# A change to a kernel

A Trainium2 kernel in raw Bass for eight cores. Each change is traced through the code before it is run; then its result is given, and at the end why.

## The inputs

From the reference program:

~~~python
kernel_name = 'mk_seq_postln_d1_jaxref_1024_4a6212'
def setup_inputs(seed: int = 0):
    np.random.seed(seed)
    _w = jnp.asarray
    def _L0_attn_setup():
        import jax, jax.numpy as jnp
        import numpy as np
        import math
        D_MODEL = 1024
        EMB = 1024
        key = jax.random.key(seed)
        ks = jax.random.split(key, 9)
        s = 1.0 / math.sqrt(EMB)
        x = jax.random.normal(ks[0], (4, 2048, EMB), dtype=jnp.float32)
        W1 = jax.random.uniform(ks[1], (EMB, EMB), minval=-s, maxval=s)
        b1 = jax.random.uniform(ks[2], (EMB,), minval=-s, maxval=s)
        W2 = jax.random.uniform(ks[3], (EMB, EMB), minval=-s, maxval=s)
        b2 = jax.random.uniform(ks[4], (EMB,), minval=-s, maxval=s)
        W3 = jax.random.uniform(ks[5], (EMB, EMB), minval=-s, maxval=s)
        b3 = jax.random.uniform(ks[6], (EMB,), minval=-s, maxval=s)
        W4 = jax.random.uniform(ks[7], (EMB, EMB), minval=-s, maxval=s)
        b4 = jax.random.uniform(ks[8], (EMB,), minval=-s, maxval=s)
        return {'x': x, 'W1': W1, 'b1': b1, 'W2': W2, 'b2': b2, 'W3': W3, 'b3': b3, 'W4': W4, 'b4': b4}
    _L0_attn_in = _L0_attn_setup()
    def _L0_ffn_setup():
        import jax, jax.numpy as jnp
        import numpy as np
        EPS = 1e-08
        key = jax.random.key(seed)
        kx, kw = jax.random.split(key)
        x = jax.random.normal(kx, (8, 4096, 1024), dtype=jnp.float32)
        weight = jax.random.normal(kw, (1024, 1024), dtype=jnp.float32) * (1.0 / np.sqrt(1024))
        return {'x': x, 'weight': weight}
    _L0_ffn_in = _L0_ffn_setup()
    _d = {
        "L0_attn_x": _L0_attn_in["x"],
        "L0_attn_W1": _L0_attn_in["W1"],
        "L0_attn_b1": _L0_attn_in["b1"],
        "L0_attn_W2": _L0_attn_in["W2"],
        "L0_attn_b2": _L0_attn_in["b2"],
        "L0_attn_W3": _L0_attn_in["W3"],
        "L0_attn_b3": _L0_attn_in["b3"],
        "L0_attn_W4": _L0_attn_in["W4"],
        "L0_attn_b4": _L0_attn_in["b4"],
        "L0_ffn_weight": _L0_ffn_in["weight"],
    }
    _x0 = _d["L0_attn_x"]
    _d["L0_attn_x"] = jax.random.normal(jax.random.fold_in(jax.random.key(seed), 1), (16, 4096, 1024), dtype=_x0.dtype)
    del _x0
    return _d
~~~

## The kernel

This version passes the check below. Parts that the changes do not touch are left out, as marked.

~~~python
import numpy as np
import ml_dtypes
from contextlib import ExitStack
import concourse.bass as bass
import concourse.mybir as mybir
from concourse.bass_utils import run_bass_kernel_spmd
from concourse.alu_op_type import AluOpType
F32 = mybir.dt.float32
BF16 = mybir.dt.bfloat16
FP8 = mybir.dt.float8e4
AX = mybir.AxisListType.X
AF = mybir.ActivationFunctionType
ADD, SUB, MUL = AluOpType.add, AluOpType.subtract, AluOpType.mult
MAXO, MINO = AluOpType.max, AluOpType.min
C1 = float(3 << 22)
NEG_BIG = -3.0e38
INV32 = 0.03125
INV127 = float(np.float32(1.0) / np.float32(127.0))
INVN = float(np.float32(1.0) / np.float32(1048576.0))
EPS_LN = 1e-5
EPS_Q = 1e-8
B, S, D = 2, 4096, 1024
NTB, TBW = 8, 512
NST = 32
NPG = 128
def build_nc():
    nc = bass.Bass("TRN2", target_bir_lowering=False)
    def ext(name, shape, dt=F32):
        return nc.dram_tensor(name, shape, dt, kind="ExternalInput").ap()
    def scratch(name, shape, dt):
        return nc.dram_tensor(name, shape, dt, kind="Internal").ap()
# ... lines 32 to 38 left out
    out = nc.dram_tensor("out", [B * S, D], F32, kind="ExternalOutput").ap()
    qts = scratch("qts", [B * 8 * 128, S], BF16)
    abh = scratch("abh", [128, 8 * D], BF16)
    wvh = scratch("wvh", [128, 8 * D], BF16)
    boh = scratch("boh", [128, D], F32)
    ctx = ExitStack()
    with ctx:
        def sem(name):
            return ctx.enter_context(nc.semaphore(name))
        def sems(name, n):
            return [sem("%s%d" % (name, i)) for i in range(n)]
        def sb(name, shape, dt=F32, c=ctx):
            return c.enter_context(nc.sbuf_tensor(name, shape, dt))
        const_ld = sem("const_ld")
        w12_ld, w2b_ld = sems("w12_ld", 4), sems("w2b_ld", 4)
        w3_ld, w4_ld = sem("w3_ld"), sem("w4_ld")
        x_ld = sems("x_ld", 8)
        wt_ld = sems("wt_ld", 2)
        a_st, wv_st, bo_st = sem("a_st"), sem("wv_st"), sem("bo_st")
        a_ld, wv_ld, bo_ld = sem("a_ld"), sem("wv_ld"), sem("bo_ld")
        q_st = sems("q_st", 8)
        qt_ld, res_ld = sems("qt_ld", 2), sems("res_ld", 2)
        pt_ld, aqt_ld = sems("pt_ld", 4), sem("aqt_ld")
        o_st = sems("o_st", 2)
        fold_mm, foldv_mm = sem("fold_mm"), sem("foldv_mm")
        bias_mm, wmean_mm = sem("bias_mm"), sem("wmean_mm")
        p_mm, s_mm, pv_mm, ffn_mm = sem("p_mm"), sem("s_mm"), sem("pv_mm"), sem("ffn_mm")
        v_step = sem("v_step")
        vecs_dv, c_dv, bo_dv = sem("vecs_dv"), sem("c_dv"), sem("bo_dv")
        fodd_ev = sem("fodd_ev")
        wrow_dv, wq_dv = sem("wrow_dv"), sem("wq_dv")
        v_ev, s_ev, negm_dv = sem("v_ev"), sem("s_ev"), sem("negm_dv")
        bn1_dv, nmr_dv, aq_dv = sem("bn1_dv"), sem("nmr_dv"), sem("aq_dv")
        o_ev, f_ev, bn2_dv, out_dv = (sem("o_ev"), sem("f_ev"), sem("bn2_dv"),
                                      sem("out_dv"))
        q_ev = sem("q_ev")
        a_step = sem("a_step")
        fold_ev, foldv_ev, u_ac, wabs_ac = (sem("fold_ev"), sem("foldv_ev"),
                                            sem("u_ac"), sem("wabs_ac"))
        rstd1_ac, x1_ac, exp_ac, rstd2_ac = (sem("rstd1_ac"), sem("x1_ac"),
                                             sem("exp_ac"), sem("rstd2_ac"))
        xT = sb("xT", [128, 8, S], BF16)
        wqT = sb("wqT", [128, 8, D], FP8)
        ub = sb("ub", [128, D])
        qtt = sb("qtt", [128, 2, 8, 128], BF16)
        r2b = [sb("r2b%d" % i, [128, D]) for i in range(2)]
        aqb = sb("aqb", [128, D], BF16)
        aqT = sb("aqT", [128, 8, 128], BF16)
# ... lines 87 to 89 left out
        cb = sb("cb", [128, 8])
# ... lines 91 to 98 left out
        VP = sb("VP", [128, NST, D], BF16)
        with ExitStack() as c1:
            A = sb("A", [128, 8, D], BF16, c1)
            Wv = sb("Wv", [128, 8, D], BF16, c1)
            bob = sb("bob", [128, D], F32, c1)
        with ExitStack() as c2:
            scor = sb("scor", [128, S], F32, c2)
            Pb = sb("Pb", [128, S], BF16, c2)
            PT = sb("PT", [128, NST, 128], BF16, c2)
            attn = sb("attn", [128, D], F32, c2)
            x1b = [sb("x1_%d" % i, [128, D], F32, c2) for i in range(2)]
        ps = ctx.enter_context(nc.psum_tensor("ps", [128, 8, TBW], F32))
        QTr = [VP[:, 4 * r:4 * r + 4, :].rearrange("p a (z t) -> p (a z) t", z=2)
               for r in range(4)]
        b2rep = aqT
        b3rep = aqb[:].rearrange("p (c m) -> p c m", c=8)
        def tensor(e):
            for p in range(4):
                e.wait_ge(w12_ld[p], 32)
                for eb in range(8):
# ... lines 119 to 122 left out
                    if p == 3:
                        mm.then_inc(fold_mm, 1)
            for p in range(4):
                e.wait_ge(w2b_ld[p], 16)
                for eb in range(8):
                    if p == 0 and eb % 2 == 0:
                        e.wait_ge(fold_ev, eb // 2 + 1)
                    elif p == 0:
                        e.wait_ge(fodd_ev, eb // 2 + 1)
                    for c in (2 * p, 2 * p + 1):
                        mm = e.matmul(ps[:, eb, :], w1s[:, c, eb * 128:(eb + 1) * 128],
# ... lines 134 to 143 left out
            for c in range(8):
                mm = e.matmul(ps[:, 4, 8:9], b2rep[:, c, :], b1b[:, c:c + 1],
                              start=(c == 0), stop=(c == 7))
            mm.then_inc(bias_mm, 1)
            for h in range(2):
                if h == 0:
                    e.wait_ge(fodd_ev, 7)
                else:
                    e.wait_ge(fold_ev, 8)
                for c in range(8):
                    mm = e.matmul(ps[:, 5 + h, :], b2rep[:, c, :],
                                  w1s[:, c, h * TBW:(h + 1) * TBW],
                                  start=(c == 0), stop=(c == 7))
                mm.then_inc(bias_mm, 1)
            e.wait_ge(fold_ev, 8)
            e.wait_ge(fodd_ev, 8)
            def proj_q(b, k):
                if k == 0 and b > 0:
                    e.wait_ge(a_ld, 16)
                    e.wait_ge(s_ev, b * NST * 4)
                e.wait_ge(x_ld[k], 16 * (b + 1))
                for fb in range(8):
                    n = b * 64 + k * 8 + fb
                    if n >= 4:
                        e.wait_ge(q_ev, n - 3)
                    for c in range(8):
                        mm = e.matmul(ps[:, n % 4, :], A[:, c, fb * 128:(fb + 1) * 128],
                                      xT[:, c, k * TBW:(k + 1) * TBW],
                                      start=(c == 0), stop=(c == 7))
                    mm.then_inc(p_mm, 1)
            def proj_v(b, k):
                for t4 in range(4):
                    for h in range(2):
                        n = b * 64 + k * 8 + t4 * 2 + h
                        if n - b * 64 < 4:
                            e.wait_ge(q_ev, n + 61)
                        else:
                            e.wait_ge(v_ev, n - 3)
                        t0 = k * TBW + t4 * 128
                        for c in range(8):
                            mm = e.matmul(ps[:, n % 4, :], xT[:, c, t0:t0 + 128],
                                          Wv[:, c, h * TBW:(h + 1) * TBW],
                                          start=(c == 0), stop=(c == 7))
                        mm.then_inc(p_mm, 1)
            def scores(b, i, j):
                T = b * NST + i
# ... lines 190 to 195 left out
                for c in range(8):
                    mm = e.matmul(ps[:, j % 4, :], qtt[:, i % 2, c, :],
                                  xT[:, c, j * TBW:(j + 1) * TBW],
                                  start=(c == 0), stop=(c == 7))
                mm.then_inc(s_mm, 1)
            def ffn(F):
                e.wait_ge(aqt_ld, 16 * (F + 1))
                if F == 0:
                    e.wait_ge(wq_dv, 8)
                else:
                    e.wait_ge(f_ev, F)
                for h in range(2):
                    for c in range(8):
                        mm = e.matmul(ps[:, 6 + h, :], aqT[:, c, :],
                                      wqT[:, c, h * TBW:(h + 1) * TBW],
                                      start=(c == 0), stop=(c == 7))
                    mm.then_inc(ffn_mm, 1)
            def attend(E_):
                if E_ > 0:
                    e.wait_ge(o_ev, E_ * 2)
                for h in range(2):
                    for q in range(4):
                        if h == 0:
                            e.wait_ge(pt_ld[q], 16 * (E_ + 1))
                        for c in range(q * 8, q * 8 + 8):
                            mm = e.matmul(ps[:, 4 + h, :], PT[:, c, :],
                                          VP[:, c, h * TBW:(h + 1) * TBW],
                                          start=(c == 0), stop=(c == NST - 1))
                        mm.then_inc(pv_mm, 1)
            for b in range(B):
                for k in range(NTB):
                    if b == 0 or k >= 2:
                        proj_q(b, k)
                if b == 0:
                    e.wait_ge(w3_ld, 16)
                    e.wait_ge(w4_ld, 16)
                    e.wait_ge(c_dv, 1)
                    e.wait_ge(u_ac, 2)
                    for n in range(16):
                        if n >= 4:
                            e.wait_ge(foldv_ev, n - 3)
                        eb, h = n // 2, n % 2
                        for c in range(8):
                            mm = e.matmul(ps[:, 4 + n % 4, :],
                                          w3s[:, c, eb * 128:(eb + 1) * 128],
                                          w4s[:, c, h * TBW:(h + 1) * TBW],
                                          start=(c == 0), stop=(c == 7))
                        mm.then_inc(foldv_mm, 1)
                    for h in range(2):
                        e.wait_ge(foldv_ev, 13 + h)
                        for c in range(8):
                            mm = e.matmul(ps[:, 4 + h, :], b3rep[:, c, :],
                                          w4s[:, c, h * TBW:(h + 1) * TBW],
                                          start=(c == 0), stop=(c == 7))
                        mm.then_inc(bias_mm, 1)
                    e.wait_ge(foldv_ev, 16)
                else:
                    e.wait_ge(wv_ld, 16)
                for k in range(NTB):
                    proj_v(b, k)
# ... lines 256 to 277 left out
        def vector(e):
            steps = [0]
            def step(ins):
                steps[0] += 1
                ins.then_inc(v_step, 1)
# ... lines 283 to 291 left out
            for n in range(1, 16, 2):
                e.wait_ge(fold_mm, n + 1)
                h, eb = n // 8, n % 8
                e.tensor_copy(out=A[:, eb, h * TBW:(h + 1) * TBW],
                              in_=ps[:, eb, :]).then_inc(fodd_ev, 1)
            e.wait_ge(bias_mm, 1)
            step(e.tensor_copy(out=dotb[:], in_=ps[:, 4, 8:9]))
            e.tensor_copy(out=cb[:], in_=ps[:, 4, 0:8]).then_inc(c_dv, 1)
            e.wait_ge(c_dv, 1)
            def q_out(k):
                for fb in range(8):
                    n = k * 8 + fb
                    if fb % 4 == 0 and k >= 4:
                        e.wait_ge(q_st[(k % 4) * 2 + fb // 4], 16)
                    e.wait_ge(p_mm, n + 1)
                    e.tensor_scalar(out=QTr[k % 4][:, fb, :], in0=ps[:, n % 4, :],
                                    scalar1=cb[:, fb:fb + 1], scalar2=None,
                                    op0=ADD).then_inc(q_ev, 1)
            def v_out(b, k):
                if k < 4:
                    e.wait_ge(q_st[2 * k], 32 * (b + 1))
                    e.wait_ge(q_st[2 * k + 1], 32 * (b + 1))
                for t4 in range(4):
                    for h in range(2):
                        n = k * 8 + t4 * 2 + h
                        e.wait_ge(p_mm, b * NPG + 64 + n + 1)
                        e.tensor_tensor(out=VP[:, k * 4 + t4, h * TBW:(h + 1) * TBW],
                                        in0=ps[:, n % 4, :],
                                        in1=bob[:, h * TBW:(h + 1) * TBW],
                                        op=ADD).then_inc(v_ev, 1)
            def w_quant(c):
                w = r2b[c % 2]
                e.wait_ge(wt_ld[c % 2], 16 * (4 + c // 2 + 1))
                step(e.tensor_scalar(out=w[:], in0=w[:], scalar1=rws[:], scalar2=1.0,
                                     op0=MUL, op1=MINO))
                e.wait_ge(v_step, steps[0])
                step(e.tensor_scalar(out=w[:], in0=w[:], scalar1=-1.0, scalar2=C1,
                                     op0=MAXO, op1=ADD))
                e.wait_ge(v_step, steps[0])
                e.tensor_scalar(out=wqT[:, c, :], in0=w[:], scalar1=-C1, scalar2=None,
                                op0=ADD, saturate=False).then_inc(wq_dv, 1)
            for b in range(B):
                if b == 0:
                    for k in range(NTB):
                        q_out(k)
                    for h in range(2):
                        e.wait_ge(bias_mm, 4 + h)
                        hs = slice(h * TBW, (h + 1) * TBW)
                        e.tensor_tensor(out=bob[:, hs], in0=ps[:, 4 + h, :],
                                        in1=bob[:, hs], op=ADD).then_inc(bo_dv, 1)
                    e.wait_ge(bo_dv, 2)
                else:
                    e.wait_ge(bo_ld, 16)
                for k in range(NTB):
                    v_out(b, k)
                    if b == 0 and k == 1:
                        e.wait_ge(wabs_ac, 8)
                        e.tensor_reduce(out=stats[:, 104:105], in_=stats[:, 96:104],
                                        axis=AX, op=ADD).then_inc(wrow_dv, 1)
                    if b == 0 and k == 2:
                        e.wait_ge(wmean_mm, 1)
# ... lines 353 to 360 left out
                for it in range(NST + 3):
                    T = b * NST + it
# ... lines 363 to 366 left out
                    def col(n, w=1):
                        return stats[:, n:n + w]
                    def scores_out(jp):
                        if jp == 0 and T > 0:
                            e.wait_ge(exp_ac, T)
                        e.wait_ge(s_mm, T * 8 + jp * 2 + 2)
                        e.tensor_scalar(
                            out=scor[:, jp * 1024:(jp + 1) * 1024],
                            in0=ps[:, (jp * 2) % 4:(jp * 2) % 4 + 2, :],
                            scalar1=1.0, scalar2=NEG_BIG, op0=MUL, op1=MAXO,
                            accum_out=col(s0 + jp)).then_inc(s_ev, 1)
# ... lines 378 to 387 left out
                    if has_q:
                        Q = T - 2
# ... lines 390 to 420 left out
                    if has_f:
                        F = T - 3
# ... lines 423 to 445 left out
                    if has_q:
                        Q = T - 2
# ... lines 448 to 460 left out
                    if has_f:
                        F = T - 3
# ... lines 463 to 475 left out
                    if has_e:
                        E_ = T - 1
# ... lines 478 to 496 left out
        def scalar(e):
            steps = [0]
            def step(ins):
                steps[0] += 1
                ins.then_inc(a_step, 1)
            for n in range(0, 16, 2):
                e.wait_ge(fold_mm, n + 1)
                h, eb = n // 8, n % 8
                e.activation(out=A[:, eb, h * TBW:(h + 1) * TBW], in_=ps[:, eb, :],
                             func=AF.Identity, bias=0.0, scale=1.0).then_inc(fold_ev, 1)
            for h in range(2):
                e.wait_ge(bias_mm, 2 + h)
                e.activation(out=ub[:, h * TBW:(h + 1) * TBW], in_=ps[:, 5 + h, :],
                             func=AF.Identity, bias=0.0, scale=1.0).then_inc(u_ac, 1)
            for n in range(16):
                e.wait_ge(foldv_mm, n + 1)
                eb, h = n // 2, n % 2
                e.activation(out=Wv[:, eb, h * TBW:(h + 1) * TBW], in_=ps[:, 4 + n % 4, :],
                             func=AF.Identity, bias=0.0, scale=1.0).then_inc(foldv_ev, 1)
            for c in range(8):
                e.wait_ge(wt_ld[c % 2], 16 * (c // 2 + 1))
# ... lines 518 to 522 left out
            def col(n):
                return stats[:, n:n + 1]
            def norm1(Q):
# ... lines 526 to 536 left out
                e.activation(out=x1b[Q % 2][:], in_=attn[:], func=AF.Identity,
                             scale=col(s2 + 28), bias=col(s2 + 29)).then_inc(x1_ac, 1)
            def expo(T):
                s0 = 64 * (T % 2)
                e.wait_ge(negm_dv, T + 1)
                if T > 0:
                    for q in range(4):
                        e.wait_ge(pt_ld[q], 16 * T)
                e.activation(out=Pb[:], in_=scor[:], func=AF.Exp, scale=INV32,
                             bias=col(s0 + 9), accum_out=col(s0 + 10)).then_inc(exp_ac, 1)
            def norm2(F):
                s3 = 64 * (F % 2)
                e.wait_ge(bn2_dv, F + 1)
                step(e.activation(out=col(s3 + 51), in_=col(s3 + 49), func=AF.Ln,
                                  bias=epsln[:], scale=1.0))
                e.wait_ge(a_step, steps[0])
                e.activation(out=col(s3 + 52), in_=col(s3 + 51), func=AF.Exp,
                             bias=0.0, scale=-0.5).then_inc(rstd2_ac, 1)
            def q_out(k):
                for fb in range(8):
                    n = 64 + k * 8 + fb
                    if fb % 4 == 0:
                        e.wait_ge(q_st[(k % 4) * 2 + fb // 4], 16 * (2 + k // 4))
                    e.wait_ge(p_mm, NPG + k * 8 + fb + 1)
                    e.activation(out=QTr[k % 4][:, fb, :], in_=ps[:, n % 4, :],
                                 func=AF.Identity, bias=cb[:, fb:fb + 1],
                                 scale=1.0).then_inc(q_ev, 1)
            for b in range(B):
                T0 = b * NST
# ... lines 566 to 572 left out
                if b + 1 < B:
                    for q in range(4):
                        e.wait_ge(pt_ld[q], 16 * (T0 + NST))
                    e.wait_ge(a_st, 16)
                    e.dma_start(out=A[:].rearrange("p c o -> p (c o)"),
                                in_=abh).then_inc(a_ld, 16)
                norm2(T0 + 29)
                norm1(T0 + 31)
                norm2(T0 + 30)
                if b + 1 < B:
                    q_out(0)
                norm2(T0 + 31)
                if b + 1 < B:
                    for k in range(1, NTB):
                        q_out(k)
        def gpsimd(e):
            def rows(w, lo, hi):
                return w[lo * 128:hi * 128, :].rearrange("(c p) o -> p c o", p=128)
            def x_load(b, k):
                e.dma_start(out=xT[:, :, k * TBW:(k + 1) * TBW],
                            in_=xf[b * D:(b + 1) * D, k * TBW:(k + 1) * TBW].rearrange(
                                "(c p) t -> p c t", p=128)).then_inc(x_ld[k], 16)
            for p in range(4):
                lo, hi = 2 * p, 2 * p + 2
                e.dma_start(out=w1s[:, lo:hi, :],
                            in_=rows(w1t, lo, hi)).then_inc(w12_ld[p], 16)
                e.dma_start(out=w2s[:, lo:hi, 0:TBW],
                            in_=rows(w2t, lo, hi)[:, :, 0:TBW]).then_inc(w12_ld[p], 16)
            for p in range(4):
                lo, hi = 2 * p, 2 * p + 2
                e.dma_start(out=w2s[:, lo:hi, TBW:D],
                            in_=rows(w2t, lo, hi)[:, :, TBW:D]).then_inc(w2b_ld[p], 16)
            for k in range(NTB):
                x_load(0, k)
            e.dma_start(out=w3s[:], in_=rows(w3t, 0, 8)).then_inc(w3_ld, 16)
            e.dma_start(out=w4s[:], in_=rows(w4, 0, 8)).then_inc(w4_ld, 16)
            for b in range(B):
                for r in range(8):
                    e.wait_ge(q_st[r], 32 * (b + 1))
                for i in range(NST):
                    T = b * NST + i
                    if T >= 2:
                        e.wait_ge(s_mm, (T - 1) * 8)
                    e.dma_start(out=qtt[:, i % 2],
                                in_=qts[b * 1024:(b + 1) * 1024,
                                        i * 128:(i + 1) * 128].rearrange(
                                            "(c p) t -> p c t", p=128)
                                ).then_inc(qt_ld[i % 2], 16)
                    if T == 0:
                        e.wait_ge(wq_dv, 8)
                    if T >= 2:
                        e.wait_ge(o_ev, (T - 1) * 2)
                    e.dma_start(out=r2b[i % 2][:],
                                in_=xt[T * 128:(T + 1) * 128, :]
                                ).then_inc(res_ld[i % 2], 16)
                if b + 1 < B:
                    for k in range(NTB):
                        e.wait_ge(s_mm, ((b + 1) * NST - 1) * 8 + k + 1)
                        if k == 2:
                            e.wait_ge(aqt_ld, 16 * ((b + 1) * NST - 1))
                        if k > 2:
                            e.wait_ge(p_mm, (b + 1) * NPG + (k - 2) * 8)
                        x_load(b + 1, k)
        def sync(e):
            for dst, src in ((b1f, b1h), (b2f, b2h), (b3f, b3h), (bob, b4h)):
                e.dma_start(out=dst[:], in_=src).then_inc(const_ld, 16)
            e.wait_ge(fold_ev, 8)
            e.wait_ge(fodd_ev, 8)
            e.dma_start(out=abh, in_=A[:].rearrange("p c o -> p (c o)")).then_inc(a_st, 16)
            def q_store(b, k):
                for h in range(2):
                    e.wait_ge(q_ev, b * 64 + k * 8 + h * 4 + 4)
                    e.dma_start(out=qts[b * 1024 + h * 512:b * 1024 + (h + 1) * 512,
                                        k * TBW:(k + 1) * TBW].rearrange(
                                            "(c p) t -> p c t", p=128),
                                in_=QTr[k % 4][:, h * 4:h * 4 + 4, :]
                                ).then_inc(q_st[(k % 4) * 2 + h], 16)
            def aq_turn(Q):
                e.wait_ge(aq_dv, Q + 1)
                if Q > 0:
                    e.wait_ge(ffn_mm, Q * 2)
                e.dma_start_transpose(out=aqT[:], in_=aqb[:]).then_inc(aqt_ld, 16)
            def out_store(F):
                e.wait_ge(out_dv, F + 1)
                e.dma_start(out=out[F * 128:(F + 1) * 128, :],
                            in_=x1b[F % 2][:]).then_inc(o_st[F % 2], 16)
            def p_turn(T):
                e.wait_ge(exp_ac, T + 1)
                for q in range(4):
                    if T > 0:
                        e.wait_ge(pv_mm, (T - 1) * 8 + 4 + q + 1)
                    e.dma_start_transpose(
                        out=PT[:, q * 8:q * 8 + 8, :],
                        in_=Pb[:, q * 1024:(q + 1) * 1024]).then_inc(pt_ld[q], 16)
            for b in range(B):
                for k in range(NTB):
                    if b == 0 or k >= 2:
                        q_store(b, k)
                if b == 0:
                    for c in range(8):
                        if c >= 2:
# ... lines 674 to 677 left out
                    e.wait_ge(foldv_ev, 16)
                    e.dma_start(out=wvh,
                                in_=Wv[:].rearrange("p c o -> p (c o)")).then_inc(wv_st, 16)
                    e.wait_ge(bo_dv, 2)
                    e.dma_start(out=boh, in_=bob[:]).then_inc(bo_st, 16)
                    for c in range(8):
                        if c >= 2:
                            e.wait_ge(wq_dv, c - 1)
                        else:
                            e.wait_ge(wabs_ac, 7 + c)
                        e.dma_start(out=r2b[c % 2][:],
                                    in_=wt[c * 128:(c + 1) * 128, :]
                                    ).then_inc(wt_ld[c % 2], 16)
                    e.wait_ge(wv_st, 16)
                    e.wait_ge(bo_st, 16)
                T0 = b * NST
                for it in range(NST):
                    if it >= 2:
# ... lines 696 to 706 left out
                if b + 1 < B:
                    q_store(b + 1, 1)
                    e.wait_ge(pv_mm, (T0 + NST) * 8)
                    e.dma_start(out=Wv[:].rearrange("p c o -> p (c o)"),
                                in_=wvh).then_inc(wv_ld, 16)
                    e.wait_ge(aq_dv, T0 + NST)
                    e.dma_start(out=bob[:], in_=boh).then_inc(bo_ld, 16)
            e.wait_ge(o_st[0], 16 * B * NST // 2)
            e.wait_ge(o_st[1], 16 * B * NST // 2)
        with nc.Block() as block:
            @block.tensor
            def _(e):
                tensor(e)
            @block.vector
            def _(e):
                vector(e)
            @block.scalar
            def _(e):
                scalar(e)
            @block.gpsimd
            def _(e):
                gpsimd(e)
            @block.sync
            def _(e):
                sync(e)
    return nc
_NC_CACHE = None
def kernel(L0_attn_x, L0_attn_W1, L0_attn_b1, L0_attn_W2, L0_attn_b2,
           L0_attn_W3, L0_attn_b3, L0_attn_W4, L0_attn_b4, L0_ffn_weight):
    global _NC_CACHE
    def f32(a):
        return np.ascontiguousarray(np.asarray(a, dtype=np.float32))
# ... lines 739 to 748 left out
    if _NC_CACHE is None:
        _NC_CACHE = build_nc()
# ... lines 751 to 764 left out
~~~

## The check

Each version is built for the chip and then run in the instruction-level simulator with its race detector on. The run must end, and the outputs must be finite and agree with the reference within bounds. A version can fail by a data race, a semaphore race, a deadlock, NaN or inf, wrong values, a read of memory that it has not written, or a refusal by the build. The simulator fills memory that was never written with NaN and refuses most reads of bytes that still belong to an earlier tile.

## Change 1, to the kernel above

~~~diff
--- before.py
+++ after.py
@@ -22,7 +22,8 @@
 B, S, D = 2, 4096, 1024
 NTB, TBW = 8, 512
 NST = 32
-NPG = 128
+NPG = 80
+NQP, NWG = 16, 6
 def build_nc():
     nc = bass.Bass("TRN2", target_bir_lowering=False)
     def ext(name, shape, dt=F32):
@@ -40,7 +41,6 @@
     qts = scratch("qts", [B * 8 * 128, S], BF16)
     abh = scratch("abh", [128, 8 * D], BF16)
     wvh = scratch("wvh", [128, 8 * D], BF16)
-    boh = scratch("boh", [128, D], F32)
     ctx = ExitStack()
     with ctx:
         def sem(name):
@@ -54,8 +54,8 @@
         w3_ld, w4_ld = sem("w3_ld"), sem("w4_ld")
         x_ld = sems("x_ld", 8)
         wt_ld = sems("wt_ld", 2)
-        a_st, wv_st, bo_st = sem("a_st"), sem("wv_st"), sem("bo_st")
-        a_ld, wv_ld, bo_ld = sem("a_ld"), sem("wv_ld"), sem("bo_ld")
+        a_st, wv_st = sem("a_st"), sem("wv_st")
+        a_ld, wv_ld = sem("a_ld"), sem("wv_ld")
         q_st = sems("q_st", 8)
         qt_ld, res_ld = sems("qt_ld", 2), sems("res_ld", 2)
         pt_ld, aqt_ld = sems("pt_ld", 4), sem("aqt_ld")
@@ -72,6 +72,8 @@
         o_ev, f_ev, bn2_dv, out_dv = (sem("o_ev"), sem("f_ev"), sem("bn2_dv"),
                                       sem("out_dv"))
         q_ev = sem("q_ev")
+        w_mm, w_ac, w_dv = sem("w_mm"), sem("w_ac"), sem("w_dv")
+        as_dv, t_dv = sem("as_dv"), sem("t_dv")
         a_step = sem("a_step")
         fold_ev, foldv_ev, u_ac, wabs_ac = (sem("fold_ev"), sem("foldv_ev"),
                                             sem("u_ac"), sem("wabs_ac"))
@@ -80,6 +82,8 @@
         xT = sb("xT", [128, 8, S], BF16)
         wqT = sb("wqT", [128, 8, D], FP8)
         ub = sb("ub", [128, D])
+        with ExitStack() as cq:
+            r67b = sb("r67b", [128, D], F32, cq)
         qtt = sb("qtt", [128, 2, 8, 128], BF16)
         r2b = [sb("r2b%d" % i, [128, D]) for i in range(2)]
         aqb = sb("aqb", [128, D], BF16)
@@ -99,6 +103,7 @@
         VP = sb("VP", [128, NST, D], BF16)
         with ExitStack() as c1:
             A = sb("A", [128, 8, D], BF16, c1)
+            AS = sb("AS", [128, 12, TBW], BF16, c1)
             Wv = sb("Wv", [128, 8, D], BF16, c1)
             bob = sb("bob", [128, D], F32, c1)
         with ExitStack() as c2:
@@ -110,6 +115,15 @@
         ps = ctx.enter_context(nc.psum_tensor("ps", [128, 8, TBW], F32))
         QTr = [VP[:, 4 * r:4 * r + 4, :].rearrange("p a (z t) -> p (a z) t", z=2)
                for r in range(4)]
+        XS = [[Wv[:, 2 * i:2 * i + 2, :].rearrange("p a (z t) -> p (a z) t", z=2)
+               for i in range(4)],
+              [VP[:, 16 + 2 * i:18 + 2 * i, :].rearrange("p a (z t) -> p (a z) t", z=2)
+               for i in range(4)]]
+        S1, S2, S4, S3 = (AS[:, 0:4, :], AS[:, 4:8, :], AS[:, 8:12, :], A[:, 0:4, TBW:D])
+        p1b = [r2b[0][:, 0:TBW], r2b[0][:, TBW:D]]
+        r6b = [r2b[1][:, 0:TBW], r2b[1][:, TBW:D]]
+        r67 = [r67b[:, 0:TBW], r67b[:, TBW:D]]
+        BKA, BKB, BKC = (0, 4), (1, 3), (2, 5)
         b2rep = aqT
         b3rep = aqb[:].rearrange("p (c m) -> p c m", c=8)
         def tensor(e):
@@ -163,7 +177,7 @@
                     e.wait_ge(s_ev, b * NST * 4)
                 e.wait_ge(x_ld[k], 16 * (b + 1))
                 for fb in range(8):
-                    n = b * 64 + k * 8 + fb
+                    n = b * NQP + k * 8 + fb
                     if n >= 4:
                         e.wait_ge(q_ev, n - 3)
                     for c in range(8):
@@ -171,12 +185,84 @@
                                       xT[:, c, k * TBW:(k + 1) * TBW],
                                       start=(c == 0), stop=(c == 7))
                     mm.then_inc(p_mm, 1)
+            def proj_q7(b, g):
+                G, P = b * NWG + g, b * 3 + g // 2
+                k0 = 2 + 2 * (g // 2)
+                c0, c1 = slice(k0 * TBW, k0 * TBW + TBW), slice((k0 + 1) * TBW,
+                                                               (k0 + 2) * TBW)
+                T1, T2, T3, T4 = XS[b]
+                mc = [slice(m * 128, m * 128 + 128) for m in (2 * (g % 2), 2 * (g % 2) + 1)]
+                md = [slice(TBW + m * 128, TBW + m * 128 + 128)
+                      for m in (2 * (g % 2), 2 * (g % 2) + 1)]
+                def product(bank, left, right, start, stop):
+                    for c in range(4):
+                        mm = e.matmul(ps[:, bank, :], left(c), right(c),
+                                      start=(start and c == 0), stop=(stop and c == 3),
+                                      skip_group_check=True)
+                    mm.then_inc(w_mm, 1)
+                e.wait_ge(x_ld[k0], 16 * (b + 1))
+                e.wait_ge(x_ld[k0 + 1], 16 * (b + 1))
+                for i in range(2):
+                    if g > 0:
+                        e.wait_ge(w_ac, 4 * (G - 1) + 3 + i)
+                    elif i == 0:
+                        e.wait_ge(q_ev, NQP * (b + 1) - 3)
+                    elif b == 0:
+                        e.wait_ge(c_dv, 1)
+                        e.wait_ge(u_ac, 2)
+                    else:
+                        e.wait_ge(o_ev, b * NST * 2)
+                    product(BKA[i], lambda c: A[:, c, mc[i]], lambda c: xT[:, c, c0],
+                            True, False)
+                e.wait_ge(as_dv, 4 * b + 2)
+                e.wait_ge(t_dv, 5 * P + 2)
+                for i in range(2):
+                    if g > 0:
+                        e.wait_ge(w_dv, 10 * (G - 1) + 7 + i)
+                    else:
+                        e.wait_ge(q_ev, NQP * (b + 1) - 2 + 2 * i)
+                    product(BKB[i], lambda c: S2[:, c, mc[i]], lambda c: T2[:, c, :],
+                            True, False)
+                for i in range(2):
+                    e.wait_ge(w_ac, 4 * G + 1 + i)
+                    product(BKA[i], lambda c: A[:, 4 + c, mc[i]],
+                            lambda c: xT[:, 4 + c, c0], False, True)
+                e.wait_ge(as_dv, 4 * b + 4)
+                e.wait_ge(t_dv, 5 * P + 3)
+                for i in range(2):
+                    e.wait_ge(w_dv, 10 * G + 1 + i)
+                    product(BKB[i], lambda c: S3[:, c, mc[i]], lambda c: T3[:, c, :],
+                            False, False)
+                e.wait_ge(t_dv, 5 * P + 4)
+                for i in range(2):
+                    if g > 0:
+                        e.wait_ge(w_dv, 10 * (G - 1) + 9 + i)
+                    elif i == 0:
+                        e.wait_ge(q_ev, NQP * (b + 1) - 1)
+                    product(BKC[i], lambda c: S1[:, c, mc[i]], lambda c: T1[:, c, :],
+                            True, False)
+                e.wait_ge(t_dv, 5 * P + 5)
+                for i in range(2):
+                    e.wait_ge(w_dv, 10 * G + 3 + i)
+                    product(BKB[i], lambda c: A[:, 4 + c, md[i]], lambda c: T4[:, c, :],
+                            False, True)
+                for i in range(2):
+                    e.wait_ge(w_dv, 10 * G + 5 + i)
+                    product(BKC[i], lambda c: S4[:, c, mc[i]],
+                            lambda c: xT[:, 4 + c, c1], False, True)
             def proj_v(b, k):
                 for t4 in range(4):
                     for h in range(2):
                         n = b * 64 + k * 8 + t4 * 2 + h
-                        if n - b * 64 < 4:
-                            e.wait_ge(q_ev, n + 61)
+                        j = n - b * 64
+                        if j == 0:
+                            e.wait_ge(w_ac, 4 * NWG * (b + 1))
+                        elif j == 1:
+                            e.wait_ge(w_dv, 10 * NWG * (b + 1) - 3)
+                        elif j == 2:
+                            e.wait_ge(w_dv, 10 * NWG * (b + 1) - 1)
+                        elif j == 3:
+                            e.wait_ge(w_dv, 10 * NWG * (b + 1) - 2)
                         else:
                             e.wait_ge(v_ev, n - 3)
                         t0 = k * TBW + t4 * 128
@@ -223,16 +309,20 @@
                                           start=(c == 0), stop=(c == NST - 1))
                         mm.then_inc(pv_mm, 1)
             for b in range(B):
-                for k in range(NTB):
-                    if b == 0 or k >= 2:
-                        proj_q(b, k)
+                if b == 0:
+                    proj_q(0, 0)
+                    proj_q(0, 1)
+                for g in range(NWG):
+                    proj_q7(b, g)
                 if b == 0:
                     e.wait_ge(w3_ld, 16)
                     e.wait_ge(w4_ld, 16)
-                    e.wait_ge(c_dv, 1)
-                    e.wait_ge(u_ac, 2)
                     for n in range(16):
-                        if n >= 4:
+                        if n == 0:
+                            e.wait_ge(w_ac, 4 * NWG)
+                        elif n == 1:
+                            e.wait_ge(w_dv, 10 * NWG)
+                        elif n >= 4:
                             e.wait_ge(foldv_ev, n - 3)
                         eb, h = n // 2, n % 2
                         for c in range(8):
@@ -298,11 +388,111 @@
             step(e.tensor_copy(out=dotb[:], in_=ps[:, 4, 8:9]))
             e.tensor_copy(out=cb[:], in_=ps[:, 4, 0:8]).then_inc(c_dv, 1)
             e.wait_ge(c_dv, 1)
+            def a_sums(b, which):
+                if b > 0 and which == 0:
+                    e.wait_ge(a_ld, 16)
+                    e.wait_ge(pv_mm, b * NST * 8)
+                if which == 0:
+                    e.tensor_tensor(out=S1, in0=A[:, 0:4, TBW:D], in1=A[:, 4:8, TBW:D],
+                                    op=ADD).then_inc(as_dv, 1)
+                elif which == 1:
+                    e.wait_ge(as_dv, 4 * b + 1)
+                    e.tensor_tensor(out=S2, in0=S1, in1=A[:, 0:4, 0:TBW],
+                                    op=SUB).then_inc(as_dv, 1)
+                elif which == 2:
+                    e.wait_ge(as_dv, 4 * b + 2)
+                    e.tensor_tensor(out=S4, in0=A[:, 4:8, 0:TBW], in1=S2,
+                                    op=SUB).then_inc(as_dv, 1)
+                else:
+                    e.wait_ge(p_mm, b * NPG + NQP)
+                    e.wait_ge(a_st, 16)
+                    e.tensor_tensor(out=S3, in0=A[:, 0:4, 0:TBW], in1=A[:, 0:4, TBW:D],
+                                    op=SUB).then_inc(as_dv, 1)
+            def x_sums(b, pi, which):
+                P, k0 = b * 3 + pi, 2 + 2 * pi
+                B11, B21 = (xT[:, 0:4, k0 * TBW:k0 * TBW + TBW],
+                            xT[:, 4:8, k0 * TBW:k0 * TBW + TBW])
+                B12, B22 = (xT[:, 0:4, (k0 + 1) * TBW:(k0 + 2) * TBW],
+                            xT[:, 4:8, (k0 + 1) * TBW:(k0 + 2) * TBW])
+                T1, T2, T3, T4 = XS[b]
+                last = 14 * (b * NWG + 2 * pi - 1)
+                if which == 0:
+                    e.wait_ge(x_ld[k0], 16 * (b + 1))
+                    e.wait_ge(x_ld[k0 + 1], 16 * (b + 1))
+                    if pi > 0:
+                        e.wait_ge(w_mm, last + 4)
+                    e.tensor_tensor(out=T2, in0=B22, in1=B12, op=SUB).then_inc(t_dv, 1)
+                    e.wait_ge(t_dv, 5 * P + 1)
+                    e.tensor_tensor(out=T2, in0=T2, in1=B11, op=ADD).then_inc(t_dv, 1)
+                elif which == 1:
+                    if pi > 0:
+                        e.wait_ge(w_mm, last + 8)
+                    e.tensor_tensor(out=T3, in0=B22, in1=B12, op=SUB).then_inc(t_dv, 1)
+                elif which == 2:
+                    if pi > 0:
+                        e.wait_ge(w_mm, last + 10)
+                    e.tensor_tensor(out=T1, in0=B12, in1=B11, op=SUB).then_inc(t_dv, 1)
+                else:
+                    if pi > 0:
+                        e.wait_ge(w_mm, last + 12)
+                    e.wait_ge(t_dv, 5 * P + 2)
+                    e.tensor_tensor(out=T4, in0=B21, in1=T2, op=SUB).then_inc(t_dv, 1)
+            def q_out7(b, g):
+                G, k0 = b * NWG + g, 2 + 2 * (g // 2)
+                K0, K1 = b * NTB + k0, b * NTB + k0 + 1
+                u0, u1 = (k0 % 4) * 2, ((k0 + 1) % 4) * 2
+                more = g % 2 == 1 and g < NWG - 1
+                ms = (2 * (g % 2), 2 * (g % 2) + 1)
+                for i in range(2):
+                    e.wait_ge(w_mm, 14 * G + 3 + i)
+                    e.wait_ge(w_ac, 4 * G + 1 + i)
+                    if G > 0:
+                        e.wait_ge(w_dv, 10 * (G - 1) + 9 + i)
+                    e.tensor_tensor(out=r6b[i], in0=ps[:, BKB[i], :], in1=p1b[i],
+                                    op=ADD).then_inc(w_dv, 1)
+                if more:
+                    x_sums(b, g // 2 + 1, 0)
+                for i in range(2):
+                    e.wait_ge(w_mm, 14 * G + 7 + i)
+                    e.tensor_tensor(out=r67[i], in0=ps[:, BKB[i], :], in1=p1b[i],
+                                    op=ADD).then_inc(w_dv, 1)
+                if more:
+                    x_sums(b, g // 2 + 1, 1)
+                e.wait_ge(q_st[u1 + 1], 16 * (K1 // 4))
+                for i in range(2):
+                    e.wait_ge(w_mm, 14 * G + 9 + i)
+                    e.wait_ge(w_dv, 10 * G + 3 + i)
+                    e.scalar_tensor_tensor(out=QTr[(k0 + 1) % 4][:, 4 + ms[i], :],
+                                           in0=ps[:, BKC[i], :],
+                                           scalar=cb[:, 4 + ms[i]:5 + ms[i]], op0=ADD,
+                                           in1=r67[i], op1=ADD).then_inc(w_dv, 1)
+                if more:
+                    x_sums(b, g // 2 + 1, 2)
+                e.wait_ge(q_st[u0 + 1], 16 * (K0 // 4))
+                for i in range(2):
+                    e.wait_ge(w_mm, 14 * G + 11 + i)
+                    e.scalar_tensor_tensor(out=QTr[k0 % 4][:, 4 + ms[i], :],
+                                           in0=ps[:, BKB[i], :],
+                                           scalar=cb[:, 4 + ms[i]:5 + ms[i]], op0=ADD,
+                                           in1=p1b[i], op1=ADD).then_inc(w_dv, 1)
+                if more:
+                    x_sums(b, g // 2 + 1, 3)
+                e.wait_ge(q_st[u1], 16 * (K1 // 4))
+                for i in range(2):
+                    e.wait_ge(w_mm, 14 * G + 13 + i)
+                    e.wait_ge(w_dv, 10 * G + 1 + i)
+                    e.scalar_tensor_tensor(out=QTr[(k0 + 1) % 4][:, ms[i], :],
+                                           in0=ps[:, BKC[i], :],
+                                           scalar=cb[:, ms[i]:ms[i] + 1], op0=ADD,
+                                           in1=r6b[i], op1=ADD).then_inc(w_dv, 1)
             def q_out(k):
                 for fb in range(8):
                     n = k * 8 + fb
-                    if fb % 4 == 0 and k >= 4:
-                        e.wait_ge(q_st[(k % 4) * 2 + fb // 4], 16)
+                    if k == 0 and fb in (2, 4, 6):
+                        if fb == 2:
+                            e.wait_ge(fold_ev, 8)
+                            e.wait_ge(fodd_ev, 8)
+                        a_sums(0, fb // 2 - 1)
                     e.wait_ge(p_mm, n + 1)
                     e.tensor_scalar(out=QTr[k % 4][:, fb, :], in0=ps[:, n % 4, :],
                                     scalar1=cb[:, fb:fb + 1], scalar2=None,
@@ -314,7 +504,7 @@
                 for t4 in range(4):
                     for h in range(2):
                         n = k * 8 + t4 * 2 + h
-                        e.wait_ge(p_mm, b * NPG + 64 + n + 1)
+                        e.wait_ge(p_mm, b * NPG + NQP + n + 1)
                         e.tensor_tensor(out=VP[:, k * 4 + t4, h * TBW:(h + 1) * TBW],
                                         in0=ps[:, n % 4, :],
                                         in1=bob[:, h * TBW:(h + 1) * TBW],
@@ -332,16 +522,24 @@
                                 op0=ADD, saturate=False).then_inc(wq_dv, 1)
             for b in range(B):
                 if b == 0:
-                    for k in range(NTB):
-                        q_out(k)
+                    q_out(0)
+                    q_out(1)
+                else:
+                    a_sums(b, 0)
+                    a_sums(b, 1)
+                    a_sums(b, 2)
+                for which in range(4):
+                    x_sums(b, 0, which)
+                a_sums(b, 3)
+                for g in range(NWG):
+                    q_out7(b, g)
+                if b == 0:
                     for h in range(2):
                         e.wait_ge(bias_mm, 4 + h)
                         hs = slice(h * TBW, (h + 1) * TBW)
                         e.tensor_tensor(out=bob[:, hs], in0=ps[:, 4 + h, :],
                                         in1=bob[:, hs], op=ADD).then_inc(bo_dv, 1)
                     e.wait_ge(bo_dv, 2)
-                else:
-                    e.wait_ge(bo_ld, 16)
                 for k in range(NTB):
                     v_out(b, k)
                     if b == 0 and k == 1:
@@ -508,6 +706,24 @@
                 e.wait_ge(bias_mm, 2 + h)
                 e.activation(out=ub[:, h * TBW:(h + 1) * TBW], in_=ps[:, 5 + h, :],
                              func=AF.Identity, bias=0.0, scale=1.0).then_inc(u_ac, 1)
+            def q_out7(b, g):
+                G, k0 = b * NWG + g, 2 + 2 * (g // 2)
+                K0 = b * NTB + k0
+                for i in range(2):
+                    e.wait_ge(w_mm, 14 * G + 1 + i)
+                    if G > 0:
+                        e.wait_ge(w_dv, 10 * (G - 1) + 7 + i)
+                    e.activation(out=p1b[i], in_=ps[:, BKA[i], :], func=AF.Identity,
+                                 bias=0.0, scale=1.0).then_inc(w_ac, 1)
+                e.wait_ge(q_st[(k0 % 4) * 2], 16 * (K0 // 4))
+                for i in range(2):
+                    m = 2 * (g % 2) + i
+                    e.wait_ge(w_mm, 14 * G + 5 + i)
+                    e.activation(out=QTr[k0 % 4][:, m, :], in_=ps[:, BKA[i], :],
+                                 func=AF.Identity, bias=cb[:, m:m + 1],
+                                 scale=1.0).then_inc(w_ac, 1)
+            for g in range(NWG):
+                q_out7(0, g)
             for n in range(16):
                 e.wait_ge(foldv_mm, n + 1)
                 eb, h = n // 2, n % 2
@@ -554,9 +770,9 @@
                              bias=0.0, scale=-0.5).then_inc(rstd2_ac, 1)
             def q_out(k):
                 for fb in range(8):
-                    n = 64 + k * 8 + fb
+                    n = NQP + k * 8 + fb
                     if fb % 4 == 0:
-                        e.wait_ge(q_st[(k % 4) * 2 + fb // 4], 16 * (2 + k // 4))
+                        e.wait_ge(q_st[(k % 4) * 2 + fb // 4], 32)
                     e.wait_ge(p_mm, NPG + k * 8 + fb + 1)
                     e.activation(out=QTr[k % 4][:, fb, :], in_=ps[:, n % 4, :],
                                  func=AF.Identity, bias=cb[:, fb:fb + 1],
@@ -583,8 +799,9 @@
                     q_out(0)
                 norm2(T0 + 31)
                 if b + 1 < B:
-                    for k in range(1, NTB):
-                        q_out(k)
+                    q_out(1)
+                    for g in range(NWG):
+                        q_out7(b + 1, g)
         def gpsimd(e):
             def rows(w, lo, hi):
                 return w[lo * 128:hi * 128, :].rearrange("(c p) o -> p c o", p=128)
@@ -630,8 +847,10 @@
                         e.wait_ge(s_mm, ((b + 1) * NST - 1) * 8 + k + 1)
                         if k == 2:
                             e.wait_ge(aqt_ld, 16 * ((b + 1) * NST - 1))
-                        if k > 2:
-                            e.wait_ge(p_mm, (b + 1) * NPG + (k - 2) * 8)
+                        if 3 <= k < 6:
+                            e.wait_ge(p_mm, (b + 1) * NPG + (k - 3) * 6 + 4)
+                        elif k >= 6:
+                            e.wait_ge(w_mm, 14 * (b + 1) * NWG + (k - 6) * 6 + 8)
                         x_load(b + 1, k)
         def sync(e):
             for dst, src in ((b1f, b1h), (b2f, b2h), (b3f, b3h), (bob, b4h)):
@@ -641,12 +860,28 @@
             e.dma_start(out=abh, in_=A[:].rearrange("p c o -> p (c o)")).then_inc(a_st, 16)
             def q_store(b, k):
                 for h in range(2):
-                    e.wait_ge(q_ev, b * 64 + k * 8 + h * 4 + 4)
+                    e.wait_ge(q_ev, b * NQP + k * 8 + h * 4 + 4)
                     e.dma_start(out=qts[b * 1024 + h * 512:b * 1024 + (h + 1) * 512,
                                         k * TBW:(k + 1) * TBW].rearrange(
                                             "(c p) t -> p c t", p=128),
                                 in_=QTr[k % 4][:, h * 4:h * 4 + 4, :]
                                 ).then_inc(q_st[(k % 4) * 2 + h], 16)
+            def q_half(b, k, h):
+                e.dma_start(out=qts[b * 1024 + h * 512:b * 1024 + (h + 1) * 512,
+                                    k * TBW:(k + 1) * TBW].rearrange(
+                                        "(c p) t -> p c t", p=128),
+                            in_=QTr[k % 4][:, h * 4:h * 4 + 4, :]
+                            ).then_inc(q_st[(k % 4) * 2 + h], 16)
+            def q_store7(b, pi):
+                G, k0 = b * NWG + 2 * pi + 1, 2 + 2 * pi
+                e.wait_ge(w_ac, 4 * G + 4)
+                q_half(b, k0, 0)
+                e.wait_ge(w_dv, 10 * G + 6)
+                q_half(b, k0 + 1, 1)
+                e.wait_ge(w_dv, 10 * G + 8)
+                q_half(b, k0, 1)
+                e.wait_ge(w_dv, 10 * G + 10)
+                q_half(b, k0 + 1, 0)
             def aq_turn(Q):
                 e.wait_ge(aq_dv, Q + 1)
                 if Q > 0:
@@ -665,9 +900,11 @@
                         out=PT[:, q * 8:q * 8 + 8, :],
                         in_=Pb[:, q * 1024:(q + 1) * 1024]).then_inc(pt_ld[q], 16)
             for b in range(B):
-                for k in range(NTB):
-                    if b == 0 or k >= 2:
-                        q_store(b, k)
+                if b == 0:
+                    q_store(0, 0)
+                    q_store(0, 1)
+                for pi in range(3):
+                    q_store7(b, pi)
                 if b == 0:
                     for c in range(8):
                         if c >= 2:
@@ -678,8 +915,6 @@
                     e.wait_ge(foldv_ev, 16)
                     e.dma_start(out=wvh,
                                 in_=Wv[:].rearrange("p c o -> p (c o)")).then_inc(wv_st, 16)
-                    e.wait_ge(bo_dv, 2)
-                    e.dma_start(out=boh, in_=bob[:]).then_inc(bo_st, 16)
                     for c in range(8):
                         if c >= 2:
                             e.wait_ge(wq_dv, c - 1)
@@ -689,7 +924,6 @@
                                     in_=wt[c * 128:(c + 1) * 128, :]
                                     ).then_inc(wt_ld[c % 2], 16)
                     e.wait_ge(wv_st, 16)
-                    e.wait_ge(bo_st, 16)
                 T0 = b * NST
                 for it in range(NST):
                     if it >= 2:
@@ -707,10 +941,11 @@
                 if b + 1 < B:
                     q_store(b + 1, 1)
                     e.wait_ge(pv_mm, (T0 + NST) * 8)
+                    e.wait_ge(aq_dv, T0 + NST)
+                    e.wait_ge(o_st[0], 16 * (T0 + NST) // 2)
+                    e.wait_ge(o_st[1], 16 * (T0 + NST) // 2)
                     e.dma_start(out=Wv[:].rearrange("p c o -> p (c o)"),
                                 in_=wvh).then_inc(wv_ld, 16)
-                    e.wait_ge(aq_dv, T0 + NST)
-                    e.dma_start(out=bob[:], in_=boh).then_inc(bo_ld, 16)
             e.wait_ge(o_st[0], 16 * B * NST // 2)
             e.wait_ge(o_st[1], 16 * B * NST // 2)
         with nc.Block() as block:
~~~

### Trace

1. Hunks in order:
   - `NPG` goes from 128 to 80, with `NQP, NWG = 16, 6`.
   - `boh`, `bo_st` and `bo_ld` go.
   - Semaphores `w_mm`, `w_ac`, `w_dv`, `as_dv`, `t_dv` are added.
   - `r67b` is freed before `qtt`; `AS` sits between `A` and `Wv`.
   - Views `XS`, `S1..S4`, `p1b`, `r6b`, `r67` and banks (0,4), (1,3), (2,5) are added.
   - Tensor: `proj_q7` replaces token blocks 2..7; `proj_v` and the V fold get new bank waits.
   - Vector: `a_sums`, `x_sums`, `q_out7`. Scalar: `q_out7`.
   - gpsimd: new x-load throttles. sync: `q_store7`, later Wv reload, no bob reload.

2. Arithmetic. With L = A transposed, L11, L12, L21, L22 are `A[0:4,:TBW]`, `A[4:8,:TBW]`, `A[0:4,TBW:]`, `A[4:8,TBW:]`. The code forms S1=L21+L22, S2=S1-L11, S4=L12-S2, S3=L11-L21, T1=B12-B11, T2=B22-B12+B11, T3=B22-B12, T4=B21-T2. Bank A is P1, then P1+P2=C11. Bank B is P6, P6+P7, then +L22·T4; adding `p1b` gives U2, U3, C21. T4's sign is flipped and the product is added, which is consistent. Bank C is P5, and with `r67` gives C22; then P5+P3 with `r6b` gives C12. This is Winograd's seven-product form. Sums are rounded to bf16; the scores are scaled by 1/32 before softmax, so the added rounding is modest.

3. Overlays. c1 is A 0–16 KiB, AS 16–28, Wv 28–44, bob 44–48. c2 is scor 0–16, Pb 16–24, PT 24–32, attn 32–36, x1b 36–44. Does dropping the bob reload read clobbered bytes? By this stack order bob lies past c2's end, so its contents survive. Wv now covers half of PT, attn and x1b.

4. Space. The named large tiles are xT 64, wqT 8, ub 4, qtt 4, r2b 8, aqb 2, aqT 2, VP 64 and c1 48: 204 KiB, 4 more than before (c2 was the larger at 44). The skill's SBUF page puts usable trn2 space near 208 KiB. Lines 87–89 and 91–98 are left out, so the exact total cannot be formed; `cb` adds 32 bytes.

5. Semaphore numbering. Per group G, `w_mm` is A 1,2; B(P6) 3,4; A(P2) 5,6; B(P7) 7,8; C(P5) 9,10; B(P4) 11,12; C(P3) 13,14. `w_dv` is r6 1,2; r67 3,4; C22 5,6; C21 7,8; C12 9,10. `w_ac` is p1 1,2; C11 3,4. At G=0, P2 waits `w_ac` 1/2, P7 waits `w_dv` 1/2, P4 waits 3/4, P3 waits 5/6: each the read of its bank. At G=3, A waits `w_ac` 11/12, B `w_dv` 27/28, C 29/30, the preceding group's last reads. All match, and synchronised mid-group reads are allowed by the PSUM page.

6. Bank entry and exit. At b=0 the last `proj_q` chains n=12..15 sit in banks 0..3; `q_ev` waits are 13 (bank 0), 14 (bank 1), 16 (bank 3), 15 (bank 2). Does bank 5 start unguarded at g=0? The product into bank 4 already waits `u_ac` 2, covering banks 5 and 6, and at b=1 `o_ev` 64 covers all attends. Exit at b=0: `proj_v` waits `w_ac` 24, `w_dv` 57, 59, 58 for banks 0, 1, 2, 3, the final reads. The V fold takes bank 4 after `w_ac` 24 and bank 5 after `w_dv` 60.

7. Scratch reuse. Can scalar overwrite `p1b` early? It waits `w_dv` 10(G-1)+7+i, C21's read, which is the last. `r6b` and `r67` are vector-only and waited through `w_dv`. At b=0 wt loads into r2b follow `q_store7(0,2)`, which waited `w_dv` 60. At b=1 gpsimd refills r2b and qtt after every `q_st` reaches 64, hence after all C12 reads. Scalar's first b=1 `p1b` write follows `norm1(31)`, whose data comes after the last residual add; that body is partly left out.

8. Operand sums. For pi=1 at b=0, `last`=14: T2 waits `w_mm` 18 (P6 of g=1), T3 22, T1 24, T4 26. Each is the last reader. PE waits `t_dv` 5P+2, +3, +4, +5 before the same products. The in-place T2 add waits 5P+1. XS[0] in Wv is consumed before PE reaches the V fold, and scalar writes Wv after `foldv_mm`. XS[1] in VP rows 16–23 follows `pv_mm` 256 and precedes `v_out`'s `p_mm` waits.

9. S3 overwrites L21. Does any reader still want it? `p_mm` 16 at b=0 and 96 at b=1 cover both full projections; `a_st` 16 covers the backup; S1 was formed earlier. P4 reads L22, in rows 4–7, untouched. AS at b=1 lands on Pb and PT: `pv_mm` 256 implies all transposes arrived and were consumed.

10. Query stores. k=4 reuses slot 0 after `q_st` 16; k=6 reuses slot 2 after 16; b=1, k=2 needs 32, k=4 needs 48. Each half store waits for both groups: G=1 gives `w_ac` 8, `w_dv` 16, 18, 20. Only one store per semaphore is outstanding before its reuse wait.

11. Cycles at the batch turn. Loads k=3,4,5 wait `p_mm` 84, 90, 96, needing only blocks 0 and 1. k=6 and 7 wait `w_mm` 92 and 98, all of g=0, which needs blocks 2 and 3. g=1's vector code then needs blocks 4 and 5, already free to load. No circle arises.

12. Wv reload. It waits `pv_mm` 256, `aq_dv` 32 and both `o_st` at 256, covering PT, attn and x1b. Could sync hang on stores it has not yet issued? The 32 stores of a batch lie in lines 696–706, left out; the closing `o_st` waits after the last batch show that those lines must issue all of that batch's stores. None of the awaited work needs Wv of batch 1, which PE wants only at `wv_ld`.

13. Operands. `scalar_tensor_tensor` has one PSUM tensor, one SBUF tensor and a `[P,1]` scalar, legal on Vector. `proj_v` counts are 16+64=80 per batch, agreeing with `NPG`; scalar's b=1 `q_out` waits `p_mm` 81 up and uses n=16 up, in the same banks as PE.

14. Weighing: no printed line gives a fault. The riskiest access is the Wv reload over x1b, closed by the two `o_st` waits; next is the unrefreshed bob, closed by its place at 44–48 KiB. Remaining doubt is the unseen space total and bf16 rounding. The forecast is a pass.

Verdict before the run: it passes the check (chance of passing: 83 in 100).

### Result

The version passed the check. It also gave the right result on a Trainium2 chip.

## Why change 1 passed

A near version failed with a data race:

~~~text
RaceCondition: Single-core race (core 0)
WRITE(r2b1) without proper synchronization with prior op READ(r2b1) which is DVE instruction #49, but this WRITE is only synchronized with DVE instructions through #47.
Prior Instruction I-13165 : DVE TensorScalarPtr out=[dt.bfloat16@VP_set+12288:[[32768, 128], [1, 512]]] in=[dt.float32@ps_set+1024:[[4096, 128], [1, 512]], dt.float32@cb_set:[[8, 128], [1, 1]], dt.float32@r2b1_set:[[1024, 128], [1, 512]]] op0=AluOpType.add reverse0=False op1=AluOpType.add reverse1=False apply_transpose=False is_tensor_scalar_addr=False is_scalar_tensor_tensor=True is_tensor_tensor_scan=False negate_second_output=False  update:S[w_dv]++1
[cut]
~~~

From that version to this one:

~~~diff
--- before.py
+++ after.py
@@ -447,4 +447,6 @@
                     e.wait_ge(w_mm, 14 * G + 3 + i)
                     e.wait_ge(w_ac, 4 * G + 1 + i)
+                    if G > 0:
+                        e.wait_ge(w_dv, 10 * (G - 1) + 9 + i)
                     e.tensor_tensor(out=r6b[i], in0=ps[:, BKB[i], :], in1=p1b[i],
                                     op=ADD).then_inc(w_dv, 1)
~~~

The easiest break is reuse of `r6b[i]` inside the Vector queue. Group G writes it in the first loop of `q_out7`, and the last statement, the C12 `scalar_tensor_tensor`, reads it as `in1=r6b[i]`. Group G+1 then rewrites the same bytes.

The near version lacked `e.wait_ge(w_dv, 10 * (G - 1) + 9 + i)`. The message's read I-13165 takes bank 2 (`ps_set+1024`) and the start of `r2b1`, which is `r6b[0]`. It writes `VP_set+12288`, which is `QTr[3]` slice 0. That is C12 at i=0. The same operands recur at G=4, but more than 49 Vector instructions precede that one, so this is G=0, the ninth `w_dv` increment. The cut message does not print the racing write. The next write of those bytes in the code is the `r6b[0]` add of G=1, and the one added wait that made the version pass stands directly before it.

The remaining waits of that add lead back only to `w_dv` 7. Scalar waits 10(G-1)+7 before the `p1b` write that gives `w_ac` 5, and PE waits 7 before its P6 product. This fits "synchronized with DVE instructions through #47" against a read at #49. The added line waits for 9, and 10 for i=1, so both reads have completed.

The deciding rule comes from the message: queue order on the Vector engine does not count as synchronization for a rewrite after a read. The Trainium skill's Vector engine page measures the hazard for read after write. The near version on a chip: not run.

The trace in hindsight. The forecast was right. Step 7 decided it, but thinly: "`r6b` and `r67` are vector-only and waited through `w_dv`" gives no number for the line that matters, 10(G-1)+9+i. Step 14 ranked the Wv reload riskiest, while the near version broke at `r6b`.

Steps 4 (the space total), 7 (the body of `norm1`) and 12 (when the `o_st` stores are issued, inferred from the closing waits) rest on left-out lines. Step 3 rests on an assumed stack order. The passing simulator run settles the build's space, the absence of a hang at the `o_st` waits and the accuracy of the bf16 sums within the check. The chip run separately gave the right result.

To carry over. When a loop rewrites a scratch buffer whose last reader is on the same Vector queue, find the wait that counts that reader's own increment or that of a later Vector compute instruction, or an explicit drain between the two, and check that waits reached through other engines do not stop at an earlier one.
